# A change to a kernel

A Trainium2 kernel in Tile for eight cores. Each change is traced through the code before it is run; then its result is given, and at the end why.

## The inputs

From the reference program:

~~~python
kernel_name = 'mk_prb_d1_jaxref_r4_26b9dd'
~~~

The reference program's inputs, by name, type and shape, before any split over the cores:

~~~text
L0_attn_x: bfloat16 [2, 2048, 256]
L0_attn_context: bfloat16 [2, 512, 256]
L0_attn_Wqkvu: bfloat16 [1024, 256]
L0_attn_bqkvu: bfloat16 [1024]
L0_attn_Wout: bfloat16 [256, 256]
L0_attn_bout: bfloat16 [256]
L0_attn_theta: bfloat16 [16, 1, 16]
L0_attn_ln_w: bfloat16 [256]
L0_attn_ln_b: bfloat16 [256]
L0_ffn_W_r: bfloat16 [256, 256]
L0_ffn_W_k: bfloat16 [256, 256]
L0_ffn_W_v: bfloat16 [256, 256]
L0_ffn_mu_r: bfloat16 [256]
L0_ffn_mu_k: bfloat16 [256]
~~~

## The kernel

This version passes the check below.

~~~python
import math
import ml_dtypes
import numpy as np
import concourse.bass as bass
from concourse import mybir
from concourse.libnrt import PhysicalAddress, get_dma_mask_from_physical, logical_to_physical_core_id
F32 = mybir.dt.float32
BF = mybir.dt.bfloat16
AF = mybir.ActivationFunctionType
OP = mybir.AluOpType
ET = mybir.EngineType
CORES = ("core_a", "core_b", "hbm")
NC = 8
EPS = 1e-5
TWO_PI = 6.283185
MAGIC = 12582912.0
def input_shard_spec():
    return {
        "L0_attn_x": (None, CORES, None),
        "L0_attn_Wout": (CORES, None),
        "L0_ffn_W_r": (CORES, None),
        "L0_ffn_W_k": (CORES, None),
        "L0_ffn_W_v": (CORES, None),
    }
def _consts():
    p = np.arange(128)
    c = np.zeros((128, 100), np.float32)
    for core in range(1, NC):
        c[:, core * 8 + core - 1] = 1.0
    c[:, 64:68] = (p[:, None] // 32 == np.arange(4)[None, :])
    c[:, 68:100] = ((p[:, None] // 16) % 2 == (np.arange(32)[None, :] // 16))
    return c
def _turns():
    w = np.arange(2048, dtype=np.float64) / (2.0 * math.pi)
    rows = []
    for _ in range(3):
        piece = w.astype(ml_dtypes.bfloat16)
        rows.append(piece)
        w = w - piece.astype(np.float64)
    return np.stack(rows)
def kernel(tc, ins, outs):
    nc = tc.nc
    nc.scalar.preload_act_table_set("silu_and_others")
    cdram = nc.inline_tensor(_consts(), name="cst_f32")
    pdram = nc.inline_tensor(_turns(), name="turns_bf")
    with tc.sbuf_pool(name="cp", bufs=1) as cp, tc.psum_pool(name="ps", bufs=8) as pp, tc.manual_schedule():
        _body(tc, nc, cp, pp, ins, outs[0], cdram, pdram)
def _body(tc, nc, cp, pp, ins, out, cdram, pdram):
    x = ins["L0_attn_x"]
    bq = ins["L0_attn_bqkvu"]
    def psum(dt=F32):
        return pp.tile([128, 512 if dt == F32 else 1024], dt, name="ps", tag="ps")
    def sb(shape, dt, name):
        return cp.tile(shape, dt, name=name)
    xs = [sb([128, 2, 256], BF, f"x{b}") for b in range(2)]
    wkv = sb([128, 4, 256], BF, "wkv")
    wqu = sb([128, 4, 256], BF, "wqu")
    wb = sb([128, 256], BF, "wb")
    cst = sb([128, 100], F32, "cst")
    turns = sb([3, 2048], BF, "turns")
    theta3 = sb([3, 256], BF, "theta3")
    mur = sb([4, 128], BF, "mur")
    pvr = sb([12, 128], BF, "pvr")
    bkr = sb([1, 256], BF, "bkr")
    bvb = sb([128, 256], BF, "bvb")
    boutr = sb([1, 256], BF, "boutr")
    W = ins["L0_attn_Wqkvu"]
    D = nc.sync.dma_start
    D(out=xs[0][:], in_=x[0].rearrange("(t p) d -> p t d", p=128))
    D(out=theta3[:], in_=ins["L0_attn_theta"][:, :, :].flatten().unsqueeze(0).broadcast_to([3, 256]))
    D(out=turns[:], in_=pdram[:, :])
    D(out=xs[1][:], in_=x[1].rearrange("(t p) d -> p t d", p=128))
    D(out=wkv[:], in_=W[256:768, :].rearrange("(r p) d -> p r d", p=128))
    for i, n in enumerate(("L0_ffn_mu_r", "L0_ffn_mu_k")):
        D(out=mur[2 * i:2 + 2 * i, :], in_=ins[n][:].rearrange("(c p) -> c p", p=128))
    D(out=wb[96:128, :], in_=ins["L0_ffn_W_v"][:, :])
    D(out=wqu[:, 0:2, :], in_=W[0:256, :].rearrange("(r p) d -> p r d", p=128))
    D(out=wqu[:, 2:4, :], in_=W[768:1024, :].rearrange("(r p) d -> p r d", p=128))
    D(out=bkr[:], in_=bq[256:512].unsqueeze(0))
    D(out=bvb[:], in_=bq[512:768].unsqueeze(0).broadcast_to([128, 256]))
    D(out=pvr[0:8, :], in_=bq[:].rearrange("(c p) -> c p", p=128))
    for i, n in enumerate(("L0_attn_ln_w", "L0_attn_ln_b")):
        D(out=pvr[8 + 2 * i:10 + 2 * i, :], in_=ins[n][:].rearrange("(c p) -> c p", p=128))
    D(out=cst[:], in_=cdram[:, :])
    D(out=boutr[:], in_=ins["L0_attn_bout"][:].unsqueeze(0))
    zed = sb([128, 512], BF, "zed")
    nc.vector.memset(zed[:], 0.0)
    ones = sb([1, 128], BF, "ones")
    nc.vector.memset(ones[:], 1.0)
    mhalf = sb([128, 2], F32, "mhalf")
    nc.vector.memset(mhalf[:], -0.5)
    halfpi = sb([128, 1], F32, "halfpi")
    nc.vector.memset(halfpi[:], math.pi / 2)
    magic = sb([128, 1], F32, "magic")
    nc.vector.memset(magic[:], MAGIC)
    ident = sb([128, 128], BF, "ident")
    def fill(n, cols=512):
        w = psum()
        for _ in range(n):
            nc.tensor.matmul(w[:, 0:cols], zed[:, 0:128], zed[:, 0:cols], start=True, stop=True)
    fill(3)
    pid_pe = nc.tensor.partition_id()
    fill(2)
    mask4 = cst[:, 64:68]
    mask2 = cst[:, 68:100]
    wkvT = sb([128, 2, 4, 128], BF, "wkvT")
    wquT = sb([128, 2, 4, 128], BF, "wquT")
    wtb = sb([128, 8, 2, 4, 32], BF, "wtb")
    sall = [sb([128, 8, 130], BF, f"sall{b}") for b in range(2)]
    pieces = [(0, 0, 0, 128), (0, 1, 0, 128)] + [(1, t, 64 * h, 64) for t in range(2) for h in range(2)]
    ybig = [sb([pc[3], 8, 256], BF, f"ybig{i}") for i, pc in enumerate(pieces)]
    ym = [[sb([128, 256], BF, f"ym{b}{t}") for t in range(2)] for b in range(2)]
    xnT = [sb([128, 2, 258], BF, f"xnT{b}") for b in range(2)]
    WO, RV, KV, WV = 0, 1, 2, 3
    with tc.collective(
        replica_groups=[list(range(NC))],
        shared_outs=[wtb[:], sall[0][:], sall[1][:]] + [y[:] for y in ybig],
        sems=9,
    ) as cc:
        nc.gpsimd.memset(ident[:], 0.0)
        nc.gpsimd.affine_select(out=ident[:], in_=ident[:], compare_op=OP.not_equal, fill=1.0, base=0, pattern=[[-1, 128]], channel_multiplier=1)
        for i, n in enumerate(("L0_attn_Wout", "L0_ffn_W_r", "L0_ffn_W_k")):
            nc.gpsimd.dma_start(out=wb[32 * i:32 * i + 32, :], in_=ins[n][:, :])
        V, A, P, T = nc.vector, nc.scalar, nc.gpsimd, nc.tensor
        yT = sb([128, 512], F32, "yT")
        ns = sb([128, 512], F32, "ns")
        ab = sb([128, 512], F32, "ab")
        tab = sb([128, 2, 2, 256], BF, "tab")
        tabT = sb([128, 2, 2, 256], BF, "tabT")
        pturn = psum()
        for t in range(2):
            T.matmul(pturn[:, 256 * t:256 * t + 256], turns[:, bass.ds(pid_pe * 256 + 128 * t, 128)], theta3[:], start=True, stop=True)
        A.activation(yT[:], pturn[:], AF.Identity, bias=magic[:])
        def w_t(src):
            pw = psum(BF)
            for r in range(4):
                for c in range(2):
                    T.transpose(pw[:, 512 * c + 128 * r:512 * c + 128 * r + 128], src[:, r, 128 * c:128 * c + 128], ident[:])
            return pw
        mv1 = [sb([128, 2, 2], F32, f"mv{b}") for b in range(2)]
        rs1 = [sb([128, 2], F32, f"rs{b}") for b in range(2)]
        def stats_a(st, src):
            for t in range(2):
                V.bn_stats(st[:, t, :], src[t])
        def stats_b(st, mv, ve, rs, between=None):
            for t in range(2):
                V.bn_aggr(mv[:, t, :], st[:, t, :])
                if between:
                    next(between)
            V.tensor_scalar(ve[:], mv[:, :, 1], EPS, None, OP.add)
            P.tensor_tensor(rs[:], ve[:], mhalf[:], OP.pow)
        st1 = [sb([128, 2, 6], F32, f"st{b}") for b in range(2)]
        ve1 = [sb([128, 2], F32, f"ve{b}") for b in range(2)]
        def ln_stats_a(b):
            stats_a(st1[b], [xs[b][:, t, :] for t in range(2)])
        def ln_stats_b(b):
            stats_b(st1[b], mv1[b], ve1[b], rs1[b])
        xnl = [sb([128, 2, 256], BF, f"xn{b}") for b in range(2)]
        def ln_apply(b):
            for t in range(2):
                V.tensor_scalar(xnl[b][:, t, :], xs[b][:, t, :], mv1[b][:, t, 0:1], rs1[b][:, t:t + 1], OP.subtract, OP.mult)
        def transposes4(dst, src):
            for t in range(2):
                for c in range(2):
                    T.transpose(dst[:, c, 128 * t:128 * t + 128], src(t, c), ident[:])
        def x_t(b):
            pt = psum(BF)
            ptv = pt[:, 0:512].rearrange("p (c n) -> p c n", c=2)
            transposes4(ptv, lambda t, c: xnl[b][:, t, 128 * c:128 * c + 128])
            return ptv
        sk = [sb([128, 2, 256], BF, f"sk{b}") for b in range(2)]
        vt = [sb([128, 2, 256], BF, f"vt{b}") for b in range(2)]
        kp = [sb([128, 2, 2, 256], BF, f"kp{b}") for b in range(2)]
        msgS = [sb([128, 130], BF, f"msgS{b}") for b in range(2)]
        def kv_bias():
            pks = [psum(), psum()]
            for pk in pks:
                T.matmul(pk[:, 0:256], ones[:], bkr[:], start=True, stop=False)
            return pks, psum()
        def kv_mm(b, pk):
            pks, pv_ = pk
            def lhs(t, c):
                return xnT[b][:, c, 2 + 128 * t:130 + 128 * t]
            for t in range(2):
                for c in range(2):
                    T.matmul(pks[t][:, 0:256], lhs(t, c), wkvT[:, c, 0:2, :], start=False, stop=(c == 1))
            for t in range(2):
                for c in range(2):
                    T.matmul(pv_[:, 256 * t:256 * t + 256], lhs(t, c), wkvT[:, c, 2:4, :], start=(c == 0), stop=(c == 1))
        def kv_act(b, t, pk):
            A.activation(sk[b][:, t, :], pk[0][t][:, 0:256], AF.Silu)
        def kv_v(b, pk):
            V.tensor_tensor(vt[b][:], pk[1][:].rearrange("p (t n) -> p t n", t=2), bvb[:].unsqueeze(1).broadcast_to([128, 2, 256]), OP.add)
        def kv_rot(b, t):
            V.tensor_tensor(kp[b][:, :, t, :], sk[b][:, t, :].unsqueeze(1).broadcast_to([128, 2, 256]), tab[:, :, t, :], OP.mult)
        def s_mm(b):
            pS = psum()
            pSv = pS[:, 0:128].rearrange("p (q n) -> p q n", q=4)
            for t in range(2):
                for q in range(4):
                    c, g = q // 2, q % 2
                    for j in range(4):
                        o = 128 * c + 32 * j
                        T.matmul(
                            pSv[32 * j:32 * j + 32, q, :], kp[b][:, g, t, o:o + 32], vt[b][:, t, o:o + 32],
                            start=(t == 0 and q == 0), stop=(t == 1), skip_group_check=True, tile_position=(0, 32 * j),
                        )
            return pSv
        def s_msg(b, pSv):
            V.tensor_tensor(msgS[b][:, 0:128].rearrange("p (q n) -> p q n", q=4), pSv, mask2.unsqueeze(1).broadcast_to([128, 4, 32]), OP.mult)
        def s_send(b):
            cc.remote_dma_broadcast_einops(sall[b][:], msgS[b][:], remote_sem=cc.sems[1 + b], repeat="R p n -> S p R n")
            cc.wait_inc(cc.sems[1 + b], 16, acquire=[sall[b][:]])
        def proj_t(b, r0):
            ps = [psum(), psum()]
            for m in range(2):
                for c in range(2):
                    T.matmul(ps[m][:, 0:256], wquT[:, c, r0 + m, :], xnT[b][:, c, 2:258], start=(c == 0), stop=(c == 1))
            return ps
        qs = [sb([128, 2, 256], BF, f"qs{b}") for b in range(2)]
        qp = [sb([128, 2, 2, 256], BF, f"qp{b}") for b in range(2)]
        uw = [sb([128, 2, 256], BF, f"uw{b}") for b in range(2)]
        ub = [sb([128, 2, 256], BF, f"ub{b}") for b in range(2)]
        lnu = sb([128, 2, 2], F32, "lnu")
        def q_act(b, ps):
            for m in range(2):
                A.activation(qs[b][:, m, :], ps[m][:, 0:256], AF.Silu, bias=pv[:, m:m + 1])
        def u_act(b, ps):
            for m in range(2):
                for i, dst in enumerate((uw, ub)):
                    A.activation(dst[b][:, m, :], ps[m][:, 0:256], AF.Identity, scale=pv[:, 8 + 2 * i + m:9 + 2 * i + m], bias=lnu[:, i, m:m + 1])
        dx = [sb([128, 2, 256], BF, f"dx{b}") for b in range(2)]
        mx = [[sb([128, 2, 256], BF, f"mx{b}{w}") for w in range(2)] for b in range(2)]
        mix = [[sb([128, 2, 256], BF, f"mix{b}{w}") for w in range(2)] for b in range(2)]
        def shift_diff(eng, b):
            eng.tensor_tensor(dx[b][:, :, 1:256], xnT[b][:, :, 3:258], xnT[b][:, :, 2:257], OP.subtract)
        def shift_mul(eng, b, w):
            for c in range(2):
                if eng is P:
                    eng.tensor_scalar(mx[b][w][:, c, 1:256], dx[b][:, c, 1:256], mu[:, w, c:c + 1], 1.0, OP.mult, OP.mult)
                else:
                    eng.tensor_scalar(mx[b][w][:, c, 1:256], dx[b][:, c, 1:256], mu[:, w, c:c + 1], None, OP.mult)
        def shift_add(eng, b, w):
            eng.tensor_tensor(mix[b][w][:, :, 1:256], mx[b][w][:, :, 1:256], xnT[b][:, :, 2:257], OP.add)
        def boundary(b):
            tmp = sb([128, 2, 8], F32, f"btmp{b}")
            xp = sb([128, 2], F32, f"xp{b}")
            d0 = sb([128, 2], F32, f"d0{b}")
            m0 = sb([128, 2, 2], F32, f"m0{b}")
            V.tensor_tensor(tmp[:], sall[b][:, :, 128:130].rearrange("p r c -> p c r"), prevm[:].unsqueeze(1).broadcast_to([128, 2, 8]), OP.mult)
            yield
            V.tensor_reduce(xp[:], tmp[:], mybir.AxisListType.X, OP.add)
            yield
            V.tensor_tensor(d0[:], xnT[b][:, :, 2], xp[:], OP.subtract)
            yield
            V.tensor_tensor(m0[:], mu[:], d0[:].unsqueeze(1).broadcast_to([128, 2, 2]), OP.mult)
            yield
            for w in range(2):
                V.tensor_tensor(mix[b][w][:, :, 0], m0[:, w], xp[:], OP.add)
            yield
        def ffn_r(b):
            pr = psum()
            for t in range(2):
                for c in range(2):
                    T.matmul(pr[:, 256 * t:256 * t + 256], mix[b][0][:, c, 128 * t:128 * t + 128], wtb[:, :, c, RV, :], start=(c == 0), stop=(c == 1))
            return pr
        def ffn_k(b):
            pk = psum()
            for m in range(2):
                for c in range(2):
                    for j in range(4):
                        T.matmul(pk[32 * j:32 * j + 32, 256 * m:256 * m + 256], wtb[:, 4 * m + j, c, KV, :], mix[b][1][:, c, :], start=(c == 0), stop=(c == 1), skip_group_check=True, tile_position=(0, 32 * j))
            return pk
        kr = [sb([128, 512], BF, f"kr{b}") for b in range(2)]
        k2 = [sb([128, 2, 256], BF, f"k2{b}") for b in range(2)]
        rt = [sb([128, 512], BF, f"rt{b}") for b in range(2)]
        f = [sb([128, 512], F32, f"f{b}") for b in range(2)]
        def ffn_v(b):
            pw = psum()
            for t in range(2):
                for c in range(2):
                    T.matmul(pw[:, 256 * t:256 * t + 256], k2[b][:, c, 128 * t:128 * t + 128], wtb[:, :, c, WV, :], start=(c == 0), stop=(c == 1))
            return pw
        def s_sum(b):
            ps = psum()
            for r in range(8):
                T.matmul(ps[:, 0:128], ident[:], sall[b][:, r, 0:128], start=(r == 0), stop=(r == 7))
            return ps
        Dd = [sb([128, 4, 4, 32], BF, f"D{b}") for b in range(2)]
        def expand(b, ps):
            V.tensor_tensor(
                Dd[b][:], ps[:, 0:128].rearrange("p (q n) -> p q n", q=4).unsqueeze(2).broadcast_to([128, 4, 4, 32]),
                mask4.unsqueeze(1).unsqueeze(3).broadcast_to([128, 4, 4, 32]), OP.mult)
        def out_mm(b):
            pos = []
            for t in range(2):
                po = psum()
                for c in range(2):
                    for g in range(2):
                        T.matmul(po[:, 128 * c:128 * c + 128], qp[b][:, g, c, 128 * t:128 * t + 128], Dd[b][:, 2 * c + g].rearrange("p j n -> p (j n)"), start=(g == 0), stop=(g == 1))
                pos.append(po)
            return pos
        mv2 = [sb([128, 2, 2], F32, f"mv2{b}") for b in range(2)]
        rs2 = [sb([128, 2], F32, f"rs2{b}") for b in range(2)]
        on = [sb([128, 2, 256], BF, f"on{b}") for b in range(2)]
        z = [sb([128, 2, 256], BF, f"z{b}") for b in range(2)]
        def out_stats(b, pos, between=None):
            st = sb([128, 2, 6], F32, f"st2{b}")
            stats_a(st, [po[:, 0:256] for po in pos])
            if between:
                next(between)
            stats_b(st, mv2[b], sb([128, 2], F32, f"ve2{b}"), rs2[b], between)
        nmr = [sb([128, 1], F32, f"nmr{b}") for b in range(2)]
        def out_shift(b):
            P.tensor_scalar(nmr[b][:], mv2[b][:, 1, 0:1], rs2[b][:, 1:2], -1.0, OP.mult, OP.mult)
        def out_norm(b, t, pos):
            if t == 1:
                A.activation(on[b][:, t, :], pos[t][:, 0:256], AF.Identity, scale=rs2[b][:, 1:2], bias=nmr[b][:])
                return
            V.tensor_scalar(on[b][:, t, :], pos[t][:, 0:256], mv2[b][:, t, 0:1], rs2[b][:, t:t + 1], OP.subtract, OP.mult)
        def out_t(b, t):
            pt = psum(BF)
            for c in range(2):
                T.transpose(pt[:, 128 * c:128 * c + 128], on[b][:, t, 128 * c:128 * c + 128], ident[:])
            return pt
        def out_gate(b, t, pt):
            V.tensor_tensor(z[b][:, :, 128 * t:128 * t + 128], pt[:, 0:256].rearrange("p (c n) -> p c n", c=2), uw[b][:, :, 128 * t:128 * t + 128], OP.mult)
        def residual(b, t):
            pz = psum()
            T.matmul(pz[:, 0:256], ident[:], xs[b][:, t, :], start=True, stop=False)
            T.matmul(pz[:, 0:256], ones[:], boutr[:], start=False, stop=False)
            for c in range(2):
                T.matmul(pz[:, 0:256], ub[b][:, c, 128 * t:128 * t + 128], wtb[:, :, c, WO, :], start=False, stop=False)
            return pz
        def out_proj(b, t, pz):
            for c in range(2):
                T.matmul(pz[:, 0:256], z[b][:, c, 128 * t:128 * t + 128], wtb[:, :, c, WO, :], start=False, stop=(c == 1))
        def result(b, t, pz):
            V.tensor_tensor(ym[b][t][:], pz[:, 0:256], f[b][:, 256 * t:256 * t + 256], OP.add)
        def square(eng, b):
            eng.tensor_tensor(k2[b][:].rearrange("p c n -> p (c n)"), kr[b][:], kr[b][:], OP.mult)
        def ffn_f(b, pw):
            V.scalar_tensor_tensor(f[b][:], rt[b][:], 1.0, pw[:], OP.add, OP.mult)
        def send(b):
            for arm in tc.SwitchCoreId([ET.Pool, ET.SP], n=512):
                r = arm.logical % 8
                first = arm.logical - r
                phys = [logical_to_physical_core_id(first + k, arm.node_id_4, trn_type="TRN2") for k in range(8)]
                pa = PhysicalAddress.from_phys(phys[0])
                masks = [get_dma_mask_from_physical(p, phys[0]) for p in phys]
                total = sum(bin(m).count("1") for m in masks)
                mine = [(i, pc) for i, pc in enumerate(pieces) if pc[0] == b]
                for i, (_, t, p0, n) in mine:
                    cc.remote_dma(ybig[i][:, r, :], ym[b][t][p0:p0 + n, :], remote_sem=cc.sems[3 + i], pid=pa.pnc, routing_id=pa.rid, dma_engine_mask=masks[r])
                if r == 0:
                    for i, (_, t, p0, n) in mine:
                        cc.wait_inc(cc.sems[3 + i], total, acquire=[ybig[i][:]])
                        nc.sync.dma_start(out=out[b].rearrange("(r t p) d -> t p r d", p=128, t=2)[t, p0:p0 + n], in_=ybig[i][:])
        pv = sb([128, 12], F32, "pv")
        mu = sb([128, 2, 2], F32, "mu")
        msgB = sb([128, 2, 4, 32], BF, "msgB")
        prevm = sb([128, 8], F32, "prevm")
        ln_stats_a(0)
        ln_stats_b(0)
        ln_stats_a(1)
        fill(2)
        pw1 = w_t(wkv)
        pM = psum(BF)
        T.transpose(pM[:, 0:4], mur[:, :], ident[0:4, 0:4])
        ln_apply(0)
        V.scalar_tensor_tensor(ns[:], yT[:], MAGIC, pturn[:], OP.subtract, OP.subtract)
        A.copy(wkvT[:].rearrange("p c r n -> p (c r n)"), pw1[:])
        ptx = x_t(0)
        pkb = kv_bias()
        pB = psum(BF)
        for c in range(2):
            T.transpose(pB[:, 128 * c:128 * c + 128], wb[:, 128 * c:128 * c + 128], ident[:])
        pBv = pB[:, 0:256].rearrange("p (c w n) -> p c w n", c=2, w=4)
        V.tensor_copy(xnT[0][:, :, 2:258], ptx)
        V.tensor_scalar(ab[:].bitcast(mybir.dt.uint32), ns[:].bitcast(mybir.dt.uint32), 0x7FFFFFFF, None, OP.bitwise_and)
        ln_stats_b(1)
        pid_pool = P.partition_id()
        fill(2, 256)
        A.activation(tab[:, 1].rearrange("p t n -> p (t n)"), ns[:], AF.Sin, scale=-TWO_PI)
        kv_mm(0, pkb)
        V.tensor_copy(mu[:], pM[:, 0:4].rearrange("p (w c) -> p w c", w=2))
        V.tensor_copy(msgB[:], pBv)
        kv_act(0, 0, pkb)
        kv_act(0, 1, pkb)
        A.activation(tab[:, 0].rearrange("p t n -> p (t n)"), ab[:], AF.Sin, scale=-TWO_PI, bias=halfpi[:])
        pw2 = w_t(wqu)
        for t in range(2):
            P.tensor_scalar(xnl[1][:, t, :], xs[1][:, t, :], mv1[1][:, t, 0:1], rs1[1][:, t:t + 1], OP.subtract, OP.mult)
        cc.remote_dma_broadcast_einops(wtb[:], msgB[:], remote_sem=cc.sems[0], repeat="R p c w n -> S p R c w n")
        cc.wait_inc(cc.sems[0], 16, acquire=[wtb[:]])
        A.copy(msgS[0][:, 128:130], xnT[0][:, :, 257])
        A.copy(wquT[:, 0].rearrange("p r n -> p (r n)"), pw2[:, 0:512])
        P.tensor_copy(prevm[:], cst[:, bass.ds(pid_pool * 8, 8)])
        kv_v(0, pkb)
        shift_diff(V, 0)
        kv_rot(0, 0)
        kv_rot(0, 1)
        shift_mul(P, 0, 1)
        shift_add(P, 0, 1)
        fill(3, 256)
        ptx = x_t(1)
        pS = s_mm(0)
        V.tensor_copy(xnT[1][:, :, 2:258], ptx)
        s_msg(0, pS)
        s_send(0)
        pP = psum(BF)
        T.transpose(pP[:, 0:12], pvr[:, :], ident[0:12, 0:12])
        A.copy(pv[:], pP[:, 0:12])
        A.copy(msgS[1][:, 128:130], xnT[1][:, :, 257])
        V.tensor_copy(wquT[:, 1].rearrange("p r n -> p (r n)"), pw2[:, 512:1024])
        pkb = kv_bias()
        kv_mm(1, pkb)
        pt2 = psum(BF)
        for g in range(2):
            ptv = pt2[:, 512 * g:512 * g + 512].rearrange("p (c n) -> p c n", c=2)
            transposes4(ptv, lambda t, c: tab[:, g, t, 128 * c:128 * c + 128])
        shift_diff(V, 1)
        shift_mul(V, 1, 1)
        kv_act(1, 0, pkb)
        kv_act(1, 1, pkb)
        A.copy(tabT[:].rearrange("p g c n -> p (g c n)"), pt2[:])
        shift_mul(P, 0, 0)
        shift_add(P, 0, 0)
        for i in range(2):
            P.tensor_tensor(lnu[:, i], pv[:, 8 + 2 * i:10 + 2 * i], pv[:, 6:8], OP.mult)
        pq = proj_t(0, 0)
        q_act(0, pq)
        kv_v(1, pkb)
        shift_add(V, 1, 1)
        kv_rot(1, 0)
        kv_rot(1, 1)
        bd0 = boundary(0)
        next(bd0)
        psum0 = s_sum(0)
        pS = s_mm(1)
        next(bd0)
        V.tensor_tensor(qp[0][:, 1], qs[0][:], tabT[:, 1], OP.mult)
        next(bd0)
        s_msg(1, pS)
        next(bd0)
        expand(0, psum0)
        next(bd0)
        s_send(1)
        P.tensor_tensor(qp[0][:, 0], qs[0][:], tabT[:, 0], OP.mult)
        pkf = ffn_k(0)
        A.activation(kr[0][:], pkf[:], AF.Relu, scale=math.sqrt(0.5))
        pos = out_mm(0)
        square(V, 0)
        pr = ffn_r(0)
        A.activation(rt[0][:], pr[:], AF.Tanh, scale=0.5)
        shift_mul(P, 1, 0)
        shift_add(P, 1, 0)
        pq = proj_t(1, 0)
        q_act(1, pq)
        bd1 = boundary(1)
        out_stats(0, pos, bd1)
        out_shift(0)
        psum1 = s_sum(1)
        pu = proj_t(0, 2)
        u_act(0, pu)
        next(bd1)
        expand(1, psum1)
        next(bd1)
        V.tensor_tensor(qp[1][:], qs[1][:].unsqueeze(1).broadcast_to([128, 2, 2, 256]), tabT[:], OP.mult)
        pw = ffn_v(0)
        pkf = ffn_k(1)
        out_norm(0, 0, pos)
        out_norm(0, 1, pos)
        A.activation(kr[1][:], pkf[:], AF.Relu, scale=math.sqrt(0.5))
        pt = [out_t(0, 0), out_t(0, 1)]
        ffn_f(0, pw)
        pz = [residual(0, 0), residual(0, 1)]
        out_gate(0, 0, pt[0])
        out_gate(0, 1, pt[1])
        out_proj(0, 0, pz[0])
        out_proj(0, 1, pz[1])
        result(0, 0, pz[0])
        result(0, 1, pz[1])
        pos1 = out_mm(1)
        send(0)
        square(V, 1)
        pr = ffn_r(1)
        A.activation(rt[1][:], pr[:], AF.Tanh, scale=0.5)
        out_stats(1, pos1)
        out_shift(1)
        pu = proj_t(1, 2)
        u_act(1, pu)
        pw = ffn_v(1)
        ffn_f(1, pw)
        out_norm(1, 0, pos1)
        out_norm(1, 1, pos1)
        pz0 = residual(1, 0)
        pt0 = out_t(1, 0)
        pz1 = residual(1, 1)
        pt1 = out_t(1, 1)
        out_gate(1, 0, pt0)
        out_proj(1, 0, pz0)
        out_gate(1, 1, pt1)
        out_proj(1, 1, pz1)
        result(1, 0, pz0)
        result(1, 1, pz1)
        send(1)
~~~

## The check

Each version is built for the chip and then run in the instruction-level simulator with its race detector on. The run must end, and the outputs must be finite and agree with the reference within bounds. A version can fail by a data race, a semaphore race, a deadlock, NaN or inf, wrong values, a read of memory that it has not written, or a refusal by the build. The simulator fills memory that was never written with NaN and refuses most reads of bytes that still belong to an earlier tile. Tile gives a tile its slot at its first write; tiles of one tag take their slots in the order in which the code first writes them, while other ready work may be reordered; a deadlock over slots is found when the kernel is built.

## Change 1, to the kernel above

~~~diff
--- before.py
+++ after.py
@@ -69,19 +69,19 @@
     D(out=xs[0][:], in_=x[0].rearrange("(t p) d -> p t d", p=128))
     D(out=theta3[:], in_=ins["L0_attn_theta"][:, :, :].flatten().unsqueeze(0).broadcast_to([3, 256]))
     D(out=turns[:], in_=pdram[:, :])
+    D(out=wkv[:], in_=W[256:768, :].rearrange("(r p) d -> p r d", p=128))
     D(out=xs[1][:], in_=x[1].rearrange("(t p) d -> p t d", p=128))
-    D(out=wkv[:], in_=W[256:768, :].rearrange("(r p) d -> p r d", p=128))
+    D(out=bkr[:], in_=bq[256:512].unsqueeze(0))
+    D(out=wb[96:128, :], in_=ins["L0_ffn_W_v"][:, :])
+    D(out=bvb[:], in_=bq[512:768].unsqueeze(0).broadcast_to([128, 256]))
+    D(out=wqu[:, 0:2, :], in_=W[0:256, :].rearrange("(r p) d -> p r d", p=128))
+    D(out=wqu[:, 2:4, :], in_=W[768:1024, :].rearrange("(r p) d -> p r d", p=128))
     for i, n in enumerate(("L0_ffn_mu_r", "L0_ffn_mu_k")):
         D(out=mur[2 * i:2 + 2 * i, :], in_=ins[n][:].rearrange("(c p) -> c p", p=128))
-    D(out=wb[96:128, :], in_=ins["L0_ffn_W_v"][:, :])
-    D(out=wqu[:, 0:2, :], in_=W[0:256, :].rearrange("(r p) d -> p r d", p=128))
-    D(out=wqu[:, 2:4, :], in_=W[768:1024, :].rearrange("(r p) d -> p r d", p=128))
-    D(out=bkr[:], in_=bq[256:512].unsqueeze(0))
-    D(out=bvb[:], in_=bq[512:768].unsqueeze(0).broadcast_to([128, 256]))
+    D(out=cst[:], in_=cdram[:, :])
     D(out=pvr[0:8, :], in_=bq[:].rearrange("(c p) -> c p", p=128))
     for i, n in enumerate(("L0_attn_ln_w", "L0_attn_ln_b")):
         D(out=pvr[8 + 2 * i:10 + 2 * i, :], in_=ins[n][:].rearrange("(c p) -> c p", p=128))
-    D(out=cst[:], in_=cdram[:, :])
     D(out=boutr[:], in_=ins["L0_attn_bout"][:].unsqueeze(0))
     zed = sb([128, 512], BF, "zed")
     nc.vector.memset(zed[:], 0.0)
@@ -101,7 +101,6 @@
     fill(3)
     pid_pe = nc.tensor.partition_id()
     fill(2)
-    mask4 = cst[:, 64:68]
     mask2 = cst[:, 68:100]
     wkvT = sb([128, 2, 4, 128], BF, "wkvT")
     wquT = sb([128, 2, 4, 128], BF, "wquT")
@@ -183,10 +182,10 @@
                 return xnT[b][:, c, 2 + 128 * t:130 + 128 * t]
             for t in range(2):
                 for c in range(2):
+                    T.matmul(pv_[:, 256 * t:256 * t + 256], lhs(t, c), wkvT[:, c, 2:4, :], start=(c == 0), stop=(c == 1))
+            for t in range(2):
+                for c in range(2):
                     T.matmul(pks[t][:, 0:256], lhs(t, c), wkvT[:, c, 0:2, :], start=False, stop=(c == 1))
-            for t in range(2):
-                for c in range(2):
-                    T.matmul(pv_[:, 256 * t:256 * t + 256], lhs(t, c), wkvT[:, c, 2:4, :], start=(c == 0), stop=(c == 1))
         def kv_act(b, t, pk):
             A.activation(sk[b][:, t, :], pk[0][t][:, 0:256], AF.Silu)
         def kv_v(b, pk):
@@ -219,23 +218,26 @@
             return ps
         qs = [sb([128, 2, 256], BF, f"qs{b}") for b in range(2)]
         qp = [sb([128, 2, 2, 256], BF, f"qp{b}") for b in range(2)]
-        uw = [sb([128, 2, 256], BF, f"uw{b}") for b in range(2)]
-        ub = [sb([128, 2, 256], BF, f"ub{b}") for b in range(2)]
-        lnu = sb([128, 2, 2], F32, "lnu")
+        ut = [sb([128, 2, 256], BF, f"ut{b}") for b in range(2)]
+        wow = sb([128, 2, 256], BF, "wow")
+        wob = sb([128, 2, 256], BF, "wob")
         def q_act(b, ps):
             for m in range(2):
                 A.activation(qs[b][:, m, :], ps[m][:, 0:256], AF.Silu, bias=pv[:, m:m + 1])
         def u_act(b, ps):
             for m in range(2):
-                for i, dst in enumerate((uw, ub)):
-                    A.activation(dst[b][:, m, :], ps[m][:, 0:256], AF.Identity, scale=pv[:, 8 + 2 * i + m:9 + 2 * i + m], bias=lnu[:, i, m:m + 1])
+                A.activation(ut[b][:, m, :], ps[m][:, 0:256], AF.Identity, bias=pv[:, 6 + m:7 + m])
+        def wout_scale():
+            for i, dst in enumerate((wow, wob)):
+                for c in range(2):
+                    A.activation(dst[:, c, :].rearrange("p (r n) -> p r n", r=8), wtb[:, :, c, WO, :], AF.Copy, scale=pv[:, 8 + 2 * i + c:9 + 2 * i + c])
         dx = [sb([128, 2, 256], BF, f"dx{b}") for b in range(2)]
         mx = [[sb([128, 2, 256], BF, f"mx{b}{w}") for w in range(2)] for b in range(2)]
         mix = [[sb([128, 2, 256], BF, f"mix{b}{w}") for w in range(2)] for b in range(2)]
         def shift_diff(eng, b):
             eng.tensor_tensor(dx[b][:, :, 1:256], xnT[b][:, :, 3:258], xnT[b][:, :, 2:257], OP.subtract)
-        def shift_mul(eng, b, w):
-            for c in range(2):
+        def shift_mul(eng, b, w, cs=(0, 1)):
+            for c in cs:
                 if eng is P:
                     eng.tensor_scalar(mx[b][w][:, c, 1:256], dx[b][:, c, 1:256], mu[:, w, c:c + 1], 1.0, OP.mult, OP.mult)
                 else:
@@ -286,18 +288,20 @@
             for r in range(8):
                 T.matmul(ps[:, 0:128], ident[:], sall[b][:, r, 0:128], start=(r == 0), stop=(r == 7))
             return ps
-        Dd = [sb([128, 4, 4, 32], BF, f"D{b}") for b in range(2)]
-        def expand(b, ps):
-            V.tensor_tensor(
-                Dd[b][:], ps[:, 0:128].rearrange("p (q n) -> p q n", q=4).unsqueeze(2).broadcast_to([128, 4, 4, 32]),
-                mask4.unsqueeze(1).unsqueeze(3).broadcast_to([128, 4, 4, 32]), OP.mult)
+        Sb = [sb([128, 4, 32], BF, f"Sb{b}") for b in range(2)]
+        def s_copy(b, ps):
+            A.copy(Sb[b][:].rearrange("p q n -> p (q n)"), ps[:, 0:128])
         def out_mm(b):
             pos = []
             for t in range(2):
                 po = psum()
                 for c in range(2):
                     for g in range(2):
-                        T.matmul(po[:, 128 * c:128 * c + 128], qp[b][:, g, c, 128 * t:128 * t + 128], Dd[b][:, 2 * c + g].rearrange("p j n -> p (j n)"), start=(g == 0), stop=(g == 1))
+                        for j in range(4):
+                            T.matmul(
+                                po[:, 128 * c + 32 * j:128 * c + 32 * j + 32], qp[b][32 * j:32 * j + 32, g, c, 128 * t:128 * t + 128], Sb[b][32 * j:32 * j + 32, 2 * c + g, :],
+                                start=(c == 0 and g == 0 and j == 0), stop=(g == 1), skip_group_check=True, tile_position=(32 * j, 0),
+                            )
                 pos.append(po)
             return pos
         mv2 = [sb([128, 2, 2], F32, f"mv2{b}") for b in range(2)]
@@ -324,21 +328,21 @@
                 T.transpose(pt[:, 128 * c:128 * c + 128], on[b][:, t, 128 * c:128 * c + 128], ident[:])
             return pt
         def out_gate(b, t, pt):
-            V.tensor_tensor(z[b][:, :, 128 * t:128 * t + 128], pt[:, 0:256].rearrange("p (c n) -> p c n", c=2), uw[b][:, :, 128 * t:128 * t + 128], OP.mult)
+            V.tensor_tensor(z[b][:, :, 128 * t:128 * t + 128], pt[:, 0:256].rearrange("p (c n) -> p c n", c=2), ut[b][:, :, 128 * t:128 * t + 128], OP.mult)
         def residual(b, t):
             pz = psum()
             T.matmul(pz[:, 0:256], ident[:], xs[b][:, t, :], start=True, stop=False)
             T.matmul(pz[:, 0:256], ones[:], boutr[:], start=False, stop=False)
             for c in range(2):
-                T.matmul(pz[:, 0:256], ub[b][:, c, 128 * t:128 * t + 128], wtb[:, :, c, WO, :], start=False, stop=False)
+                T.matmul(pz[:, 0:256], ut[b][:, c, 128 * t:128 * t + 128], wob[:, c, :], start=False, stop=False)
             return pz
         def out_proj(b, t, pz):
             for c in range(2):
-                T.matmul(pz[:, 0:256], z[b][:, c, 128 * t:128 * t + 128], wtb[:, :, c, WO, :], start=False, stop=(c == 1))
+                T.matmul(pz[:, 0:256], z[b][:, c, 128 * t:128 * t + 128], wow[:, c, :], start=False, stop=(c == 1))
         def result(b, t, pz):
             V.tensor_tensor(ym[b][t][:], pz[:, 0:256], f[b][:, 256 * t:256 * t + 256], OP.add)
-        def square(eng, b):
-            eng.tensor_tensor(k2[b][:].rearrange("p c n -> p (c n)"), kr[b][:], kr[b][:], OP.mult)
+        def square(b):
+            A.activation(k2[b][:].rearrange("p c n -> p (c n)"), kr[b][:], AF.Square)
         def ffn_f(b, pw):
             V.scalar_tensor_tensor(f[b][:], rt[b][:], 1.0, pw[:], OP.add, OP.mult)
         def send(b):
@@ -360,148 +364,150 @@
         mu = sb([128, 2, 2], F32, "mu")
         msgB = sb([128, 2, 4, 32], BF, "msgB")
         prevm = sb([128, 8], F32, "prevm")
+        def xn1(t):
+            V.tensor_scalar(xnl[1][:, t, :], xs[1][:, t, :], mv1[1][:, t, 0:1], rs1[1][:, t:t + 1], OP.subtract, OP.mult)
         ln_stats_a(0)
         ln_stats_b(0)
-        ln_stats_a(1)
         fill(2)
         pw1 = w_t(wkv)
-        pM = psum(BF)
-        T.transpose(pM[:, 0:4], mur[:, :], ident[0:4, 0:4])
         ln_apply(0)
         V.scalar_tensor_tensor(ns[:], yT[:], MAGIC, pturn[:], OP.subtract, OP.subtract)
         A.copy(wkvT[:].rearrange("p c r n -> p (c r n)"), pw1[:])
         ptx = x_t(0)
-        pkb = kv_bias()
         pB = psum(BF)
         for c in range(2):
             T.transpose(pB[:, 128 * c:128 * c + 128], wb[:, 128 * c:128 * c + 128], ident[:])
         pBv = pB[:, 0:256].rearrange("p (c w n) -> p c w n", c=2, w=4)
+        pkb = kv_bias()
         V.tensor_copy(xnT[0][:, :, 2:258], ptx)
+        V.tensor_copy(msgB[:], pBv)
         V.tensor_scalar(ab[:].bitcast(mybir.dt.uint32), ns[:].bitcast(mybir.dt.uint32), 0x7FFFFFFF, None, OP.bitwise_and)
-        ln_stats_b(1)
+        cc.remote_dma_broadcast_einops(wtb[:], msgB[:], remote_sem=cc.sems[0], repeat="R p c w n -> S p R c w n")
+        cc.wait_inc(cc.sems[0], 16, acquire=[wtb[:]])
         pid_pool = P.partition_id()
-        fill(2, 256)
+        shift_diff(P, 0)
         A.activation(tab[:, 1].rearrange("p t n -> p (t n)"), ns[:], AF.Sin, scale=-TWO_PI)
         kv_mm(0, pkb)
-        V.tensor_copy(mu[:], pM[:, 0:4].rearrange("p (w c) -> p w c", w=2))
-        V.tensor_copy(msgB[:], pBv)
+        A.activation(tab[:, 0].rearrange("p t n -> p (t n)"), ab[:], AF.Sin, scale=-TWO_PI, bias=halfpi[:])
         kv_act(0, 0, pkb)
         kv_act(0, 1, pkb)
-        A.activation(tab[:, 0].rearrange("p t n -> p (t n)"), ab[:], AF.Sin, scale=-TWO_PI, bias=halfpi[:])
+        ln_stats_a(1)
+        ln_stats_b(1)
         pw2 = w_t(wqu)
-        for t in range(2):
-            P.tensor_scalar(xnl[1][:, t, :], xs[1][:, t, :], mv1[1][:, t, 0:1], rs1[1][:, t:t + 1], OP.subtract, OP.mult)
-        cc.remote_dma_broadcast_einops(wtb[:], msgB[:], remote_sem=cc.sems[0], repeat="R p c w n -> S p R c w n")
-        cc.wait_inc(cc.sems[0], 16, acquire=[wtb[:]])
+        pt2 = psum(BF)
+        for g in (1, 0):
+            ptv = pt2[:, 512 * g:512 * g + 512].rearrange("p (c n) -> p c n", c=2)
+            transposes4(ptv, lambda t, c: tab[:, g, t, 128 * c:128 * c + 128])
+        pM = psum(BF)
+        T.transpose(pM[:, 0:4], mur[:, :], ident[0:4, 0:4])
+        pP = psum(BF)
+        T.transpose(pP[:, 0:12], pvr[:, :], ident[0:12, 0:12])
         A.copy(msgS[0][:, 128:130], xnT[0][:, :, 257])
-        A.copy(wquT[:, 0].rearrange("p r n -> p (r n)"), pw2[:, 0:512])
+        A.copy(wquT[:].rearrange("p c r n -> p (c r n)"), pw2[:])
         P.tensor_copy(prevm[:], cst[:, bass.ds(pid_pool * 8, 8)])
         kv_v(0, pkb)
-        shift_diff(V, 0)
+        V.tensor_copy(mu[:], pM[:, 0:4].rearrange("p (w c) -> p w c", w=2))
         kv_rot(0, 0)
         kv_rot(0, 1)
-        shift_mul(P, 0, 1)
+        shift_mul(P, 0, 1, (0,))
+        pS = s_mm(0)
+        xn1(0)
+        s_msg(0, pS)
+        xn1(1)
+        s_send(0)
+        shift_mul(P, 0, 1, (1,))
         shift_add(P, 0, 1)
-        fill(3, 256)
+        A.copy(pv[:], pP[:, 0:12])
+        A.copy(tabT[:].rearrange("p g c n -> p (g c n)"), pt2[:])
+        pq = proj_t(0, 0)
         ptx = x_t(1)
-        pS = s_mm(0)
         V.tensor_copy(xnT[1][:, :, 2:258], ptx)
-        s_msg(0, pS)
-        s_send(0)
-        pP = psum(BF)
-        T.transpose(pP[:, 0:12], pvr[:, :], ident[0:12, 0:12])
-        A.copy(pv[:], pP[:, 0:12])
+        q_act(0, pq)
         A.copy(msgS[1][:, 128:130], xnT[1][:, :, 257])
-        V.tensor_copy(wquT[:, 1].rearrange("p r n -> p (r n)"), pw2[:, 512:1024])
         pkb = kv_bias()
         kv_mm(1, pkb)
-        pt2 = psum(BF)
-        for g in range(2):
-            ptv = pt2[:, 512 * g:512 * g + 512].rearrange("p (c n) -> p c n", c=2)
-            transposes4(ptv, lambda t, c: tab[:, g, t, 128 * c:128 * c + 128])
         shift_diff(V, 1)
         shift_mul(V, 1, 1)
         kv_act(1, 0, pkb)
         kv_act(1, 1, pkb)
-        A.copy(tabT[:].rearrange("p g c n -> p (g c n)"), pt2[:])
-        shift_mul(P, 0, 0)
-        shift_add(P, 0, 0)
-        for i in range(2):
-            P.tensor_tensor(lnu[:, i], pv[:, 8 + 2 * i:10 + 2 * i], pv[:, 6:8], OP.mult)
-        pq = proj_t(0, 0)
-        q_act(0, pq)
+        P.tensor_tensor(qp[0][:, 0], qs[0][:], tabT[:, 0], OP.mult)
         kv_v(1, pkb)
         shift_add(V, 1, 1)
-        kv_rot(1, 0)
-        kv_rot(1, 1)
         bd0 = boundary(0)
         next(bd0)
+        kv_rot(1, 0)
+        next(bd0)
+        kv_rot(1, 1)
+        pu = proj_t(0, 2)
+        u_act(0, pu)
         psum0 = s_sum(0)
         pS = s_mm(1)
         next(bd0)
         V.tensor_tensor(qp[0][:, 1], qs[0][:], tabT[:, 1], OP.mult)
+        s_copy(0, psum0)
         next(bd0)
         s_msg(1, pS)
         next(bd0)
-        expand(0, psum0)
-        next(bd0)
         s_send(1)
-        P.tensor_tensor(qp[0][:, 0], qs[0][:], tabT[:, 0], OP.mult)
+        wout_scale()
+        shift_mul(P, 0, 0)
         pkf = ffn_k(0)
         A.activation(kr[0][:], pkf[:], AF.Relu, scale=math.sqrt(0.5))
         pos = out_mm(0)
-        square(V, 0)
+        square(0)
+        pq = proj_t(1, 0)
+        q_act(1, pq)
+        out_stats(0, pos)
+        out_shift(0)
+        shift_add(V, 0, 0)
         pr = ffn_r(0)
         A.activation(rt[0][:], pr[:], AF.Tanh, scale=0.5)
+        pw = ffn_v(0)
+        pz = [residual(0, 0), residual(0, 1)]
+        bd1 = boundary(1)
+        next(bd1)
+        out_norm(0, 0, pos)
+        next(bd1)
+        out_norm(0, 1, pos)
+        psum1 = s_sum(1)
+        s_copy(1, psum1)
+        pt = [out_t(0, 0), out_t(0, 1)]
+        V.tensor_tensor(qp[1][:], qs[1][:].unsqueeze(1).broadcast_to([128, 2, 2, 256]), tabT[:], OP.mult)
+        next(bd1)
         shift_mul(P, 1, 0)
-        shift_add(P, 1, 0)
-        pq = proj_t(1, 0)
-        q_act(1, pq)
-        bd1 = boundary(1)
-        out_stats(0, pos, bd1)
-        out_shift(0)
-        psum1 = s_sum(1)
-        pu = proj_t(0, 2)
-        u_act(0, pu)
         next(bd1)
-        expand(1, psum1)
         next(bd1)
-        V.tensor_tensor(qp[1][:], qs[1][:].unsqueeze(1).broadcast_to([128, 2, 2, 256]), tabT[:], OP.mult)
-        pw = ffn_v(0)
-        pkf = ffn_k(1)
-        out_norm(0, 0, pos)
-        out_norm(0, 1, pos)
-        A.activation(kr[1][:], pkf[:], AF.Relu, scale=math.sqrt(0.5))
-        pt = [out_t(0, 0), out_t(0, 1)]
         ffn_f(0, pw)
-        pz = [residual(0, 0), residual(0, 1)]
+        pos1 = out_mm(1)
         out_gate(0, 0, pt[0])
         out_gate(0, 1, pt[1])
+        pkf = ffn_k(1)
+        A.activation(kr[1][:], pkf[:], AF.Relu, scale=math.sqrt(0.5))
         out_proj(0, 0, pz[0])
         out_proj(0, 1, pz[1])
+        out_stats(1, pos1)
+        out_shift(1)
         result(0, 0, pz[0])
         result(0, 1, pz[1])
-        pos1 = out_mm(1)
         send(0)
-        square(V, 1)
+        square(1)
+        shift_add(V, 1, 0)
+        pu = proj_t(1, 2)
+        u_act(1, pu)
         pr = ffn_r(1)
         A.activation(rt[1][:], pr[:], AF.Tanh, scale=0.5)
-        out_stats(1, pos1)
-        out_shift(1)
-        pu = proj_t(1, 2)
-        u_act(1, pu)
         pw = ffn_v(1)
-        ffn_f(1, pw)
+        pz0 = residual(1, 0)
+        pz1 = residual(1, 1)
         out_norm(1, 0, pos1)
         out_norm(1, 1, pos1)
-        pz0 = residual(1, 0)
         pt0 = out_t(1, 0)
-        pz1 = residual(1, 1)
         pt1 = out_t(1, 1)
         out_gate(1, 0, pt0)
+        out_gate(1, 1, pt1)
         out_proj(1, 0, pz0)
-        out_gate(1, 1, pt1)
         out_proj(1, 1, pz1)
+        ffn_f(1, pw)
         result(1, 0, pz0)
         result(1, 1, pz1)
         send(1)
~~~

### Trace

1. Hunks in order.
 - Loads: the `D(...)` queue is reordered; `wkv` comes before `xs[1]`, `cst` before `pvr`.
 - `mask4` is dropped.
 - `kv_mm`: the `pv_` matmuls now precede the `pks` ones.
 - `uw`, `ub`, `lnu` are replaced by `ut`, `wow`, `wob`; `u_act` is narrower; `wout_scale` is new, on `wtb`, `pv`.
 - `shift_mul` gains `cs`.
 - `Dd`/`expand` become `Sb`/`s_copy`; `out_mm` becomes 16 matmuls per bank with `tile_position=(32 * j, 0)`.
 - `out_gate`, `residual`, `out_proj` use the new names; `square` moves to `A`.
 - The body is reordered: PSUM tag `ps`, `cc.sems[0]`, and the engines of several operations.

2. Loads. Do the moved loads still precede their readers? Every `D(...)` is traced before the first compute on its tile, and Tile orders reader after writer. `mask4` has no remaining reader, since `expand` is gone. Closed.

3. `kv_mm`. `kv_bias` opens `pks[0]` and `pks[1]` with `start=True`, each in its own bank. `pv_` is a third bank, so its `start=(c == 0)` clears no bits of theirs. Inside `pv_`, the t=1 start clears the bank's bits after t=0 has finished both c; data is kept, so columns 0:256 stay right.

4. The `u` algebra. Before, z was on·(w·(u+b_u)) and the offset term was lnb·(u+b_u), both times Wout. Now `ut` = u + `pv[:, 6+m]`, `wow` row 128c+p is scaled by `pv[:, 8+c]`, and `wob` by `pv[:, 10+c]`. `pvr` rows 8:10 are ln_w and 10:12 ln_b, so the products agree. Shapes: `dst[:, c, :]` viewed as [128, 8, 32] against `wtb[:, :, c, WO, :]`, also [128, 8, 32]. The scale is a [128,1] fp32 per-partition operand, which the Trainium skill allows an ACTIVATE. `wout_scale()` is traced after `A.copy(pv...)` and after the `cc.wait_inc` that acquires `wtb`; `residual` follows it. Nothing unwritten is read.

5. Boundary generators: `boundary` yields five times. `bd0` gets next calls after construction, after `kv_rot(1, 0)`, after `s_mm(1)`, after `s_copy(0, psum0)` and after `s_msg(1, pS)`: five, all before `ffn_k(0)`. `bd1` gets five before `ffn_k(1)`. `mix[0][0]` is completed by `shift_mul(P, 0, 0)` and `shift_add(V, 0, 0)` before `ffn_r(0)`; `mix[1][0]` by `shift_mul(P, 1, 0)` and `shift_add(V, 1, 0)` before `ffn_r(1)`. `shift_mul(P, 0, 1, (0,))` and `(1,)` cover both c before `shift_add(P, 0, 1)`. All mix columns have writers.

6. Early broadcast. `msgB` needs only `pB`, which needs `wb` and `ident`, both earlier. Could `cc.wait_inc(cc.sems[0], 16, ...)` now hold work that a peer's send needs? Each core's send is traced before its wait and depends on nothing behind that wait. `shift_diff(P, 0)` and the second `pow` follow; `xn1` on V waits for the `pow`, and no path runs from there to a peer's `msgB`. No cycle. Wait counts of 16 are unchanged, one semaphore per broadcast.

7. PSUM slots, eight banks. First stretch after the fills: `pturn`, `pw1`, `ptx`, `pB`, two `pks`, `pv_` = 7. Then `pw2`, `pt2`, `pM`, `pP` join the three `pkb` banks = 7, and `pS` makes 8; the readers that free older ones (`ns`, `wkvT` copy, `xnT` copy, `msgB` copy) need no later matmul. Middle: `pos` 2, `pw`, `pz` 2, `psum1`, `pt` 2 = 8 after `rt[0]` frees `pr` and `q_act(1, pq)` frees `pq`; both readers are on A with earlier inputs. At `out_mm(1)`, `ffn_f(0, pw)`, `s_copy(1, psum1)` and the `out_norm` readers of `pos` are already traced. Last: `pos1` 2, `pw`, `pz0`, `pz1`, `pt0`, `pt1` = 7, with `pu` and `pr` freed by A. No slot deadlock appears.

8. `out_mm` values. For t=0 the first matmul (c=0, g=0, j=0) has start and M=128, so bits clear in the bank over all four quadrants. j=1 writes columns 32:64, bits clear, so it overwrites; g=1 finds bits set and adds; c=1 writes 128:256, again overwriting first. `Sb[32j.., 2c+g, :]` with `qp[32j..]` is the nonzero block of the old `Dd`. Values are right if the writes land one after another. Both operands start at partition 32j, matching the row tile.

9. Do the writes land one after another? With `tile_position=(32 * j, 0)`, j=0..3 are four row tiles: (0,0), (32,0), (64,0), (96,0). Each has M=128, so each writes all 128 PSUM partitions, at 32 columns each, of the single `po = psum()`. The Trainium skill's PSUM page says different row tiles cannot access one bank at the same time, that software must synchronise them, and that measured cases in one bank × quadrant raise `PSUM_COLLISION`. Its TensorE page shows row tiles starting about 4 ns apart and running concurrently; a 32-column stream is about 13 ns warm, so j=0 and j=1 overlap.

10. Does any line order them? The four matmuls follow each other directly on `T`, with no operation on another engine between. Tile gives two TensorE instructions queue order only, which is enough except across row tiles; the Trainium skill's Tile page says to give each row tile its own PSUM tile. Here one `po` serves all four. MATMULs start and complete in program order, but that does not keep concurrent streams out of the bank. The column tiles in `s_mm` and `ffn_k` are a different case: they write disjoint quadrants from one row group. The suspicion stands; `skip_group_check=True` does not touch ordering.

11. Remaining places. `square` on A writes `k2[b]` from `kr[b]` before `ffn_v`. P's `out_shift(1)` and `shift_mul(P, 1, 0)` now precede `send(0)`, so core 0's wait there blocks nothing needed later on P. `msgS[1]` columns 128:130 are written before `s_send(1)`. These hold.

12. Weighing. Values, slots, semaphores and coverage all close. The one open access is `out_mm`: four row tiles into one bank with nothing between them, on every core, for b=0 first. The forecast is a PSUM bank conflict reported at `out_mm(0)`; the residual doubt is whether the detector models row-tile concurrency, since in plain issue order the sums come out right.

Verdict before the run: it fails with a data race (chance of passing: 36 in 100).

### Result

The version failed with a data race.

~~~text
concourse.bass_interp.WorkerRaceCondition: Worker process crashed during simulation: 1 (exit code 1), 2 (exit code 1), 4 (exit code 1), 5 (exit code 1), 6 (exit code 1), 7 (exit code 1), 8 (exit code 1)
Worker 1 raised bass_rust.PsumBankConflict: PSUM bank conflict (core 0): PE WRITE(ps_509) and the earlier PE WRITE(ps_509) both use PSUM bank 3, partitions 0-31, and nothing orders them: the earlier instruction is PE instruction #324 and engine PE is only synchronized with PE instructions through #290. PSUM collision: two Tensor Engine matmuls from different row tiles (stationary operands at SBUF partitions 0 and 32, tiling mode 32x128) write the same PSUM bank quadrant (partitions 0-127 and 0-127) without ordering. The PE array runs different row tiles of one tiling mode concurrently; on trn2 [cut]
Prior Instruction I-510 :  PE Matmult wait:S[Activation_88]>=18 out=[dt.float32@ps_509_set:[[512, 128], [1, 32]]] in=[dt.bfloat16@Sb0_233_set:[[128, 32], [1, 32]], dt.bfloat16@qp0_209_set:[[1024, 32], [1, 128]]] start_tensor_calc=True stop_tensor_calc=False tile_size=(32, 128) tile_position=(0, 0) ldweights=False  layer=timed_kernel
Current Instruction I-511 :  PE Matmult out=[dt.float32@ps_509_set+32:[[512, 128], [1, 32]]] in=[dt.bfloat16@Sb0_233_set+4096:[[128, 32], [1, 32]], dt.bfloat16@qp0_209_set+32768:[[1024, 32], [1, 128]]] start_tensor_calc=False stop_tensor_calc=False tile_size=(32, 128) tile_position=(32, 0) ldweights=False  layer=timed_kernel
Prior Instruction Traceback:
File "kernel.py", line 47, in kernel
_body(tc, nc, cp, pp, ins, outs[0], cdram, pdram)
File "kernel.py", line 456, in _body
pos = out_mm(0)
File "kernel.py", line 301, in out_mm
T.matmul(
~~~

## Trying a fix

Steps 9 and 10 found this: I-510 and I-511 are j=0 and j=1 of `out_mm(0)`, row tiles (0, 0) and (32, 0), both writing `ps_509`, PSUM bank 3. The repair needs one row tile per bank; zero-padded diagonal blocks supply it without more banks.

~~~diff
--- before.py
+++ after.py
@@ -289,7 +289,10 @@
                 T.matmul(ps[:, 0:128], ident[:], sall[b][:, r, 0:128], start=(r == 0), stop=(r == 7))
             return ps
-        Sb = [sb([128, 4, 32], BF, f"Sb{b}") for b in range(2)]
+        Sb = [sb([128, 4, 4, 32], BF, f"Sb{b}") for b in range(2)]
+        for s in Sb:
+            P.memset(s[:], 0.0)
         def s_copy(b, ps):
-            A.copy(Sb[b][:].rearrange("p q n -> p (q n)"), ps[:, 0:128])
+            for j in range(4):
+                A.copy(Sb[b][32 * j:32 * j + 32, :, j, :], ps[32 * j:32 * j + 32, 0:128].rearrange("p (q n) -> p q n", q=4))
         def out_mm(b):
             pos = []
@@ -298,9 +301,5 @@
                 for c in range(2):
                     for g in range(2):
-                        for j in range(4):
-                            T.matmul(
-                                po[:, 128 * c + 32 * j:128 * c + 32 * j + 32], qp[b][32 * j:32 * j + 32, g, c, 128 * t:128 * t + 128], Sb[b][32 * j:32 * j + 32, 2 * c + g, :],
-                                start=(c == 0 and g == 0 and j == 0), stop=(g == 1), skip_group_check=True, tile_position=(32 * j, 0),
-                            )
+                        T.matmul(po[:, 128 * c:128 * c + 128], qp[b][:, g, c, 128 * t:128 * t + 128], Sb[b][:, 2 * c + g].rearrange("p j n -> p (j n)"), start=(g == 0), stop=(g == 1))
                 pos.append(po)
             return pos
~~~

Each `out_mm` matmul now spans all 128 rows, so no two row tiles meet in a bank. `P.memset` zeroes `Sb` before `A` writes block j on partitions 32j, giving the old block-diagonal operand for both b. PSUM allocation order is unchanged; SBUF grows by 768 bytes per partition per tile. The remaining risks are the partition-sliced copies and a later fault in the residual or send stretch that this conflict hid; both look small. Chance of passing: 88 in 100.

The patched version passed the check.

The run confirms that full 128-row matmuls over a zero-padded `Sb` end the conflict for both b; the patched version was not run on a chip. The patch cures the fault. The try's "needs one row tile per bank" is too strict, since a wait that orders the writes of different row tiles would also meet the rule. The patch gives up the 32-row tiles of `out_mm` and replaces one `A.copy` per b with four, plus a `P.memset`. The copy stays on `A` and `mask4` stays dropped. No other printed place needs mending.

## Why change 1 failed

The deciding rule is in the Trainium skill's PSUM page and in the message: different row tiles of one tiling mode may not write the same PSUM bank and quadrant at once, and software must order them. Distinct columns do not help. Before the change each `out_mm` matmul contracted over all 128 partitions, so one full row tile served the bank.

A chip would be expected to raise the same collision: the page reports error 1004 measured at 4 or more fp32 columns per matmul in one bank × quadrant, and here there are 32.

The trace in hindsight. The forecast was right, with the right cause: steps 9 and 10 decided it, and step 10 used the rule for two TensorE writes correctly. Step 9's "so j=0 and j=1 overlap" is an inference: the 4 ns spacing of row tiles was measured at N=512, and the floor given for back-to-back matmuls in general is about 25 ns, against 13.3 ns of streaming at N=32. The measured collision at 4 or more columns carries the point instead. Step 10's "from one row group" is false for `s_mm` and `ffn_k`: they contract over 128 partitions, so all four 32-row groups, as one row tile.

Steps 6 and 11 reason as if `cc.wait_inc` could hold later work on an engine. As called here, it only declares that the semaphore will gain the count and itself holds no engine, in a switch arm too; this core's later accesses of the `acquire` buffers wait. The conclusions of both steps stand, and the patched version passed with those lines unchanged. Step 11's "now" is also wrong for `shift_mul(P, 1, 0)`, which preceded `send(0)` in the original as well. The failing run settles step 12's doubt: the detector does model row-tile concurrency.

To carry over. When a change splits one matmul into row tiles with `tile_position=(32 * j, 0)`, check whether different j write the same PSUM bank and quadrants with no wait that orders them: TensorE queue order does not separate them, and disjoint columns do not either.
